# Third phase of the graph layer: block pipeline stretched from two rounds to three, with the PSUM banks, `ya` copy and step slots rearranged

A Trainium2 kernel in raw Bass, reviewed for correctness before it was run.

## The reference

~~~python
import numpy as np
import jax
import jax.numpy as jnp
def _softmax(x, axis=-1):
    return jax.nn.softmax(x, axis=axis)
def _gelu(x):
    return jax.nn.gelu(x, approximate=True)
def _silu(x):
    return jax.nn.silu(x)
def _sigmoid(x):
    return jax.nn.sigmoid(x)
def _layernorm(x, axis=-1, eps=1e-05):
    m = jnp.mean(x, axis=axis, keepdims=True)
    v = jnp.var(x, axis=axis, keepdims=True)
    return (x - m) / jnp.sqrt(v + eps)
def _scatter_add(tgt, idx, src, axis=0):
    return tgt.at[idx].add(src)
def _segment_sum(src, seg, n):
    return jax.ops.segment_sum(src, seg, n)
kernel_name = 'mk_gps_d1_gnn_r8_81b1bc'
def setup_inputs(seed: int=0):
    np.random.seed(seed)
    _w = jnp.asarray
    def _rec_inputs():
        import jax
        import jax.numpy as jnp
        _gk = jax.random.key(seed)
        x = -0.0002117 + 1 * jax.random.normal(jax.random.fold_in(_gk, 1), (12500, 256), jnp.float32)
        src = jax.random.randint(jax.random.fold_in(_gk, 2), (200000,), 0, 12500, jnp.int32)
        dst = jax.random.randint(jax.random.fold_in(_gk, 3), (200000,), 0, 12500, jnp.int32)
        _o = jnp.argsort(dst, stable=True)
        src = src[_o]
        dst = dst[_o]
        edge_weight = jax.random.uniform(jax.random.fold_in(_gk, 12), (200000,), jnp.float32, 0.0, 1)
        return (x, src, dst, edge_weight)
    x, src, dst, edge_weight = _rec_inputs()
    def _L0_gnn_setup():
        import jax, jax.numpy as jnp
        import numpy as np
        N_NODES = 12500
        key = jax.random.key(seed)
        k = jax.random.split(key, 7)
        N, E, F_IN, F_OUT = (N_NODES, 400000, 256, 256)
        stdv = 1.0 / np.sqrt(F_OUT)
        return {'x': jax.random.normal(k[0], (N, F_IN), dtype=jnp.float32), 'edge_row': jax.random.randint(k[1], (E,), 0, N, dtype=jnp.int32), 'edge_col': jax.random.randint(k[2], (E,), 0, N, dtype=jnp.int32), 'edge_val': jax.random.uniform(k[3], (E,), dtype=jnp.float32), 'weight': jax.random.uniform(k[4], (F_IN, F_OUT), dtype=jnp.float32, minval=-stdv, maxval=stdv), 'learnable_diag': 0.01 * jax.random.normal(k[5], (F_IN,), dtype=jnp.float32), 'bias': jax.random.uniform(k[6], (F_OUT,), dtype=jnp.float32, minval=-stdv, maxval=stdv)}
    _L0_gnn_all = _L0_gnn_setup()
    _L0_gnn_in = {k: v for k, v in _L0_gnn_all.items() if k in ('weight', 'learnable_diag', 'bias')}
    del _L0_gnn_all
    def _L0_mix_setup():
        import jax, jax.numpy as jnp
        import numpy as np
        HEADS = 8
        DIM_HEAD = 64
        EPS = 1e-05
        def _inst_norm_lastdim(t):
            mu = jnp.mean(t, axis=-1, keepdims=True)
            var = jnp.mean(jnp.square(t - mu), axis=-1, keepdims=True)
            return (t - mu) * jax.lax.rsqrt(var + EPS)
        key = jax.random.key(seed)
        k1, k2, k3, k4 = jax.random.split(key, 4)
        b, n, dim = (4, 1024, 256)
        inner = HEADS * DIM_HEAD
        x = jax.random.normal(k1, (b, n, dim), dtype=jnp.float32)
        Wqkv = jax.random.normal(k2, (3 * inner, dim), dtype=jnp.float32) * (1.0 / np.sqrt(dim))
        Wout = jax.random.normal(k3, (dim, inner), dtype=jnp.float32) * (1.0 / np.sqrt(inner))
        bout = jax.random.normal(k4, (dim,), dtype=jnp.float32) * 0.01
        return {'x': x, 'Wqkv': Wqkv, 'Wout': Wout, 'bout': bout}
    _L0_mix_all = _L0_mix_setup()
    _L0_mix_in = {k: v for k, v in _L0_mix_all.items() if k in ('Wqkv', 'Wout', 'bout')}
    del _L0_mix_all
    def _L0_ffn_setup():
        import jax, jax.numpy as jnp
        import numpy as np
        DIM = 256
        H = 8
        D = 64
        G = 64
        INNER = H * D
        SCALE = D ** (-0.5)
        key = jax.random.key(seed)
        ks = jax.random.split(key, 12)
        B, N = (4, 2048)
        x = jax.random.normal(ks[0], (B, N, DIM), dtype=jnp.float32)
        s = lambda fan_in: 1.0 / np.sqrt(fan_in)
        W_fx = jax.random.normal(ks[1], (DIM, INNER), dtype=jnp.float32) * s(DIM)
        b_fx = jnp.zeros((INNER,), dtype=jnp.float32)
        W_x = jax.random.normal(ks[2], (DIM, INNER), dtype=jnp.float32) * s(DIM)
        b_x = jnp.zeros((INNER,), dtype=jnp.float32)
        A = jax.random.normal(ks[3], (G, D), dtype=jnp.float32)
        Q, _ = jnp.linalg.qr(A.T)
        W_slice = Q[:, :G].astype(jnp.float32)
        b_slice = jnp.zeros((G,), dtype=jnp.float32)
        W_q = jax.random.normal(ks[4], (D, D), dtype=jnp.float32) * s(D)
        W_k = jax.random.normal(ks[5], (D, D), dtype=jnp.float32) * s(D)
        W_v = jax.random.normal(ks[6], (D, D), dtype=jnp.float32) * s(D)
        W_out = jax.random.normal(ks[7], (INNER, DIM), dtype=jnp.float32) * s(INNER)
        b_out = jnp.zeros((DIM,), dtype=jnp.float32)
        temperature = jnp.ones((1, H, 1, 1), dtype=jnp.float32) * 0.5
        return {'x': x, 'W_fx': W_fx, 'b_fx': b_fx, 'W_x': W_x, 'b_x': b_x, 'W_slice': W_slice, 'b_slice': b_slice, 'W_q': W_q, 'W_k': W_k, 'W_v': W_v, 'W_out': W_out, 'b_out': b_out, 'temperature': temperature}
    _L0_ffn_all = _L0_ffn_setup()
    _L0_ffn_in = {k: v for k, v in _L0_ffn_all.items() if k in ('W_fx', 'b_fx', 'W_x', 'b_x', 'W_slice', 'b_slice', 'W_q', 'W_k', 'W_v', 'W_out', 'b_out', 'temperature')}
    del _L0_ffn_all
    return {'x': x, 'src': src, 'dst': dst, 'edge_weight': edge_weight, 'L0_gnn_weight': _L0_gnn_in['weight'], 'L0_gnn_learnable_diag': _L0_gnn_in['learnable_diag'], 'L0_gnn_bias': _L0_gnn_in['bias'], 'L0_mix_Wqkv': _L0_mix_in['Wqkv'], 'L0_mix_Wout': _L0_mix_in['Wout'], 'L0_mix_bout': _L0_mix_in['bout'], 'L0_ffn_W_fx': _L0_ffn_in['W_fx'], 'L0_ffn_b_fx': _L0_ffn_in['b_fx'], 'L0_ffn_W_x': _L0_ffn_in['W_x'], 'L0_ffn_b_x': _L0_ffn_in['b_x'], 'L0_ffn_W_slice': _L0_ffn_in['W_slice'], 'L0_ffn_b_slice': _L0_ffn_in['b_slice'], 'L0_ffn_W_q': _L0_ffn_in['W_q'], 'L0_ffn_W_k': _L0_ffn_in['W_k'], 'L0_ffn_W_v': _L0_ffn_in['W_v'], 'L0_ffn_W_out': _L0_ffn_in['W_out'], 'L0_ffn_b_out': _L0_ffn_in['b_out'], 'L0_ffn_temperature': _L0_ffn_in['temperature']}
def reference(x, src, dst, edge_weight, L0_gnn_weight, L0_gnn_learnable_diag, L0_gnn_bias, L0_mix_Wqkv, L0_mix_Wout, L0_mix_bout, L0_ffn_W_fx, L0_ffn_b_fx, L0_ffn_W_x, L0_ffn_b_x, L0_ffn_W_slice, L0_ffn_b_slice, L0_ffn_W_q, L0_ffn_W_k, L0_ffn_W_v, L0_ffn_W_out, L0_ffn_b_out, L0_ffn_temperature):
    import jax
    import jax.numpy as jnp
    def _L0_gnn_ref(x, edge_row, edge_col, edge_val, weight, learnable_diag, bias):
        import jax, jax.numpy as jnp
        import numpy as np
        N_NODES = 12500
        gathered = edge_val[:, None] * x[edge_col]
        e1 = jax.ops.segment_sum(gathered, edge_row, num_segments=N_NODES)
        e2 = e1 * (learnable_diag + 1.0)
        e4 = x - e2
        out = e4 @ weight + bias
        return out
    def _L0_mix_ref(x, Wqkv, Wout, bout):
        import jax, jax.numpy as jnp
        import numpy as np
        HEADS = 8
        DIM_HEAD = 64
        EPS = 1e-05
        def _inst_norm_lastdim(t):
            mu = jnp.mean(t, axis=-1, keepdims=True)
            var = jnp.mean(jnp.square(t - mu), axis=-1, keepdims=True)
            return (t - mu) * jax.lax.rsqrt(var + EPS)
        b, n, dim = x.shape
        qkv = jnp.einsum('bnc,fc->bnf', x, Wqkv)
        q, k, v = jnp.split(qkv, 3, axis=-1)
        def to_heads(t):
            return t.reshape(b, n, HEADS, DIM_HEAD).transpose(0, 2, 1, 3)
        q, k, v = (to_heads(q), to_heads(k), to_heads(v))
        k = _inst_norm_lastdim(k)
        v = _inst_norm_lastdim(v)
        dots = jnp.einsum('bhnd,bhne->bhde', k, v)
        out = jnp.einsum('bhnd,bhde->bhne', q, dots) / n
        out = out.transpose(0, 2, 1, 3).reshape(b, n, HEADS * DIM_HEAD)
        return jnp.einsum('bnf,cf->bnc', out, Wout) + bout
    def _L0_ffn_ref(x, W_fx, b_fx, W_x, b_x, W_slice, b_slice, W_q, W_k, W_v, W_out, b_out, temperature):
        import jax, jax.numpy as jnp
        import numpy as np
        DIM = 256
        H = 8
        D = 64
        G = 64
        INNER = H * D
        SCALE = D ** (-0.5)
        B, N, _ = x.shape
        fx_mid = (x @ W_fx + b_fx).reshape(B, N, H, D).transpose(0, 2, 1, 3)
        x_mid = (x @ W_x + b_x).reshape(B, N, H, D).transpose(0, 2, 1, 3)
        temp = jnp.clip(temperature, 0.1, 5.0)
        slice_weights = jax.nn.softmax((x_mid @ W_slice + b_slice) / temp, axis=-1)
        slice_norm = slice_weights.sum(axis=2)
        slice_token = jnp.einsum('bhnc,bhng->bhgc', fx_mid, slice_weights)
        slice_token = slice_token / (slice_norm[..., None] + 1e-05)
        q = slice_token @ W_q
        k = slice_token @ W_k
        v = slice_token @ W_v
        attn = jax.nn.softmax(jnp.einsum('bhgc,bhkc->bhgk', q, k) * SCALE, axis=-1)
        out_slice = jnp.einsum('bhgk,bhkc->bhgc', attn, v)
        out_x = jnp.einsum('bhgc,bhng->bhnc', out_slice, slice_weights)
        out_x = out_x.transpose(0, 2, 1, 3).reshape(B, N, INNER)
        return out_x @ W_out + b_out
    xn = _layernorm(x, axis=-1)
    x = x + _L0_gnn_ref(xn, src, dst, edge_weight, L0_gnn_weight, L0_gnn_learnable_diag, L0_gnn_bias) + _L0_mix_ref(xn[None], L0_mix_Wqkv, L0_mix_Wout, L0_mix_bout)[0]
    x = x + _L0_ffn_ref(_layernorm(x, axis=-1)[None], L0_ffn_W_fx, L0_ffn_b_fx, L0_ffn_W_x, L0_ffn_b_x, L0_ffn_W_slice, L0_ffn_b_slice, L0_ffn_W_q, L0_ffn_W_k, L0_ffn_W_v, L0_ffn_W_out, L0_ffn_b_out, L0_ffn_temperature)[0]
    return x
_drawn_inputs = setup_inputs
def setup_inputs(seed=0):
    import zlib
    import numpy as np
    out = dict(_drawn_inputs(seed))
    spreads = {'L0_ffn_b_fx': (0.0, 0.1),
     'L0_ffn_b_x': (0.0, 0.8),
     'L0_ffn_b_slice': (0.0, 0.8),
     'L0_ffn_b_out': (0.0, 0.1),
     'L0_ffn_temperature': (0.5, 0.6)}
    factors = {'L0_gnn_learnable_diag': 7.472,
     'L0_mix_bout': 8.0,
     'L0_ffn_W_fx': 3.091,
     'L0_ffn_W_x': 8.0,
     'L0_ffn_W_slice': 8.0,
     'L0_ffn_W_q': 8.0,
     'L0_ffn_W_k': 8.0}
    for name, (base, spread) in spreads.items():
        noise = np.random.default_rng([zlib.crc32(name.encode()), seed]).standard_normal(out[name].shape)
        drawn = base * np.exp(spread * noise) if base else spread * noise
        out[name] = jnp.asarray(drawn.astype(out[name].dtype))
    for name, factor in factors.items():
        out[name] = (out[name] * factor).astype(out[name].dtype)
    return out
~~~

## The kernel before

This version passed the check below.

Parts that the change does not touch are left out, as marked.

~~~python
from contextlib import ExitStack
import concourse.bass as bass
from concourse import mybir
F32 = mybir.dt.float32
BF16 = mybir.dt.bfloat16
I32 = mybir.dt.int32
ALU = mybir.AluOpType
ACT = mybir.ActivationFunctionType
AX = mybir.AxisListType
P = 128
N, D = 12500, 256
E = 200000
H, DH, G = 8, 64, 64
INNER = H * DH
NPAIR = H // 2
NBLK = -(-N // P)
LAST = N - (NBLK - 1) * P
NPAD = NBLK * P
EPS = 1e-5
KC = D // P
GC = 4
GU = 4
NGRP = NBLK * GU
ECOL = NGRP * GC
EFULL = E // P
NBK = NBLK + 1
NLO = 8
NHI = -(-NBK // NLO)
CG = 8
TMAX = (E + NBLK * (P - 1)) // P
RT = -(-TMAX // NBLK)
NTILE = NBLK * RT
NT = -(-TMAX // P) * P
NTX = NT + 2 * RT
LAG = 2
assert (ECOL * P - E) // P + 1 + TMAX <= NTX and NTILE + RT <= NTX
assert ECOL >= EFULL + 1 and ECOL % (2 * CG) == 0
class Chain:
    def __init__(self, engine, sem):
        self.engine, self.sem, self.n = engine, sem, 0
    def __call__(self, instruction):
        self.n += 1
        instruction.then_inc(self.sem, 1)
        self.engine.wait_ge(self.sem, self.n)
def split_rows(link, vec, out, rows, masks, t1, t2, acc):
    n = rows.shape[1]
# ... lines 47 to 55 left out
def gps_layer(nc, x, src, dst, edge_weight, gnn_w, gnn_diag, gnn_b, wqkv, wqkv_t, wout_t, bout,
              w_fx, b_fx, w_x_t, b_x, w_slice, b_slice, w_q, w_k, w_v, w_out, b_out, temp, out):
    with ExitStack() as ctx:
        def allocator(stack):
            def sb(name, shape, dt=F32):
                return stack.enter_context(nc.sbuf_tensor(name, shape, dt))
            def ps(name, shape, dt=F32):
                return stack.enter_context(nc.psum_tensor(name, shape, dt))
            return sb, ps
        def sem(name):
            return ctx.enter_context(nc.semaphore(name))
        def sems(name, n):
            return [sem(f"{name}{k}") for k in range(n)]
        xn_d = nc.dram_tensor("xn_table", (NPAD, D), F32).ap()
        xnt_d = nc.dram_tensor("xn_transposed", (NBLK, P, D), F32).ap()
        rec_d = nc.dram_tensor("sorted_edges", (NTX * P, 4), F32).ap()
        tb_d = nc.dram_tensor("tile_blocks", (NTX,), I32).ap()
        swt_d = nc.dram_tensor("slice_weights_t", (NBLK, P, INNER), F32).ap()
# ... lines 74 to 87 left out
        def row_of(t):
            return big[:, bass.ds(t, 1), :].rearrange("p a b -> p (a b)")
        edges = ExitStack()
        esb, _ = allocator(edges)
# ... lines 92 to 96 left out
        phase = ExitStack()
        sb, ps = allocator(phase)
        NCG = ECOL // CG
        CB = 14
        NCB = NCG // CB
        assert NCB * CB == NCG and NCB % 2 == 0
        srci = sb("srci", [P, ECOL], I32)
        dsti = sb("dsti", [P, ECOL], I32)
# ... lines 105 to 128 left out
        tbi = sb("tbi", [P, NT // P], I32)
        pc2 = ps("pc2", [CG * NHI, CG, NLO])
        pcnt = ps("pcnt", [P, NHI, NLO])
        a_src = sem("a_src")
        a_rest = sem("a_rest")
# ... lines 134 to 148 left out
        NPOOL = 15
        zfull = NTX * 4 // 512
        with nc.Block() as block:
            @block.sync
            def _(sp):
# ... lines 154 to 170 left out
            def _(pool):
# ... lines 172 to 178 left out
                number(tno[:, :], NT // P, NT // P)
                pool.iota(limit[:, :], pattern=[[RT, NBLK]], base=RT * LAG, channel_multiplier=0,
                          allow_small_or_imprecise_dtypes=True).then_inc(a_pool, 1)
                pool.memset(onesb[:, :], 1.0).then_inc(a_pool, 1)
# ... lines 183 to 217 left out
            def _(pe):
                pe.wait_ge(a_pool, NPOOL)
                pe.wait_ge(a_zero, 1)
                nc.tensor.matmul(pc2[:, :, :], onesb[:, 0:CG * NHI], ohz[:, :].rearrange("p (c l) -> p c l", l=NLO),
                                 start=True, stop=False, skip_group_check=True)
                with pe.Fori(0, NCB // 2) as i:
                    for par in range(2):
                        pe.wait_ge(a_oh, 4 * i + 2 * par + 2)
# ... lines 226 to 233 left out
            def _(dve):
# ... lines 235 to 244 left out
                dve.wait_ge(a_pool, NPOOL)
                with dve.Fori(0, NCB // 2) as i:
                    for par in range(2):
                        dve.wait_ge(a_ohfree[par], i)
# ... lines 249 to 275 left out
                link(nc.vector.tensor_tensor(over[:, :], incl[:, 0:NBLK], limit[:, :], ALU.is_gt))
                with nc.allow_low_precision(reason="0 or 1"):
                    link(nc.vector.tensor_reduce(apart[:, :], over[0:1, :], AX.X, ALU.max))
                dve.wait_ge(a_rest, 64)
# ... lines 280 to 287 left out
        phase = ExitStack()
        sb, ps = allocator(phase)
        iob_b = iob[:, :].unsqueeze(1).to_broadcast(oh_shape)
        wkv = sb("wkv", [P, KC, 2 * INNER])
# ... lines 292 to 314 left out
        at = sb("at", [P, NPAIR, D])
        pr = ps("pr", [P, 2, 512])
        pt = ps("pt", [P, 512])
        pkv = ps("pkv", [P, 2, 512])
        pdots = ps("pdots", [P, 512])
        ptr = ps("ptr", [P, 512])
        def ranks(k):
            return pr[:, k, 0:GC * NBK].rearrange("p (c b) -> p c b", b=NBK)
        b_wkv = sem("b_wkv")
        b_chain = sem("b_chain")
# ... lines 325 to 359 left out
        b_m = sem("b_m")
        with nc.Block() as block:
            @block.sync
            def _(sp):
                def stores(i):
# ... lines 365 to 367 left out
                    sp.dma_start(xnt_d[bass.ds(i, 1), :, :].rearrange("o p f -> (o p) f"),
                                 xnt[:, :, :].rearrange("p c n -> p (c n)")).then_inc(b_xst, 16)
                with sp.Fori(0, NBLK - 1) as i:
                    sp.wait_ge(b_xn, i)
                    sp.dma_start(xs[:, :], x[bass.ds(i * P, P), :]).then_inc(b_xs, 16)
# ... lines 373 to 379 left out
            def _(pool):
                with pool.Fori(1, NBLK + 1) as turn:
                    for u in range(GU):
                        pool.wait_ge(a_zrec, 16)
# ... lines 384 to 392 left out
            def _(act):
# ... lines 394 to 397 left out
                act.wait_ge(b_total, 1)
                nc.scalar.copy(base[:, 0, :], pt[:, 0:NBK]).then_inc(b_base, 1)
                with act.Fori(0, NBLK) as i:
                    def stage_records(u):
                        act.wait_ge(b_scat[u], 16 * GC * i)
                        nc.scalar.copy(recs[:, u, :, :], rec[:, bass.ds((i * GU + u) * GC, GC), :]
                                       ).then_inc(b_rec[u], 1)
                    def copy_total(u):
                        act.wait_ge(b_total, i * GU + u + 2)
                        nc.scalar.copy(base[:, (u + 1) % 2, :], pt[:, 0:NBK]).then_inc(b_base, 1)
                    stage_records(0)
                    act.wait_ge(b_var, i + 1)
# ... lines 410 to 415 left out
                    act.wait_ge(b_xst, 16 * i)
                    nc.scalar.copy(xnt[:, :, :].rearrange("p c n -> p (c n)"), ptr[:, 0:D]).then_inc(b_xnt, 1)
                    copy_total(1)
                    nc.scalar.copy(row_of(i), zer[:, 0:D]).then_inc(b_big, 1)
                    act.wait_ge(b_kv, i + 1)
                    act.wait_ge(b_ss, i)
# ... lines 422 to 424 left out
                    act.wait_ge(b_dots, i)
                    nc.scalar.copy(ksb[:, :], pkv[:, 0, :]).then_inc(b_k, 1)
                    stage_records(2)
                    copy_total(2)
# ... lines 429 to 433 left out
            def _(pe):
                nc.tensor.matmul(pt[:, 0:NBK], ident[:, :], base0[:, :], start=True, stop=False,
                                 skip_group_check=True).then_inc(b_total, 1)
                nc.tensor.matmul(pdots[:, :], ident[:, :], zer[:, :], start=True, stop=False, skip_group_check=True)
                with pe.Fori(0, NBLK) as i:
                    def rank(u):
                        par, k = u % 2, u // 2
# ... lines 441 to 457 left out
                    for c in range(KC):
                        last = nc.tensor.transpose(ptr[:, c * P:(c + 1) * P], xnb[:, c * P:(c + 1) * P], ident[:, :])
                    last.then_inc(b_tr, 1)
                    rank(1)
# ... lines 462 to 481 left out
                for j in range(NPAIR):
                    pe.wait_ge(b_ats, j)
                    nc.tensor.matmul(ptr[:, 0:D], ndots[:, j, :], wq[:, j, :], start=True, stop=True).then_inc(b_at, 1)
                pe.wait_ge(b_ats, NPAIR)
                for c in range(KC):
# ... lines 487 to 491 left out
            def _(dve):
# ... lines 493 to 503 left out
                centre_weights()
                with dve.Fori(0, NBLK) as i:
                    def place(u):
                        par, k = u % 2, u // 2
# ... lines 508 to 511 left out
                        dve.wait_ge(b_scat[u], 16 * GC * i)
                        with nc.allow_low_precision(reason="one whole number below 2^24 among zeros"):
                            nc.vector.tensor_reduce(pos[:, u, :], prod[:, par, :, :], AX.X, ALU.add
                                                    ).then_inc(b_pos[u], 1)
# ... lines 516 to 564 left out
                for j in range(NPAIR):
                    dve.wait_ge(b_at, j + 1)
                    nc.vector.tensor_copy(at[:, j, :], ptr[:, 0:D]).then_inc(b_ats, 1)
                dve.wait_ge(b_m, 1)
                nc.vector.tensor_copy(wx1[:, 0, :], pkv[:, 0, 0:D])
# ... lines 570 to 576 left out
        phase = ExitStack()
        sb, ps = allocator(phase)
        NCH = NT // P
        gidx = sb("gidx", [P, NTX], I32)
# ... lines 581 to 586 left out
        zer = sb("zer_c", [P, INNER])
        first = ExitStack()
        fsb, _ = allocator(first)
        tl = fsb("tl", [P, NCH, P, 4])
        gw = fsb("gw", [P, KC, D])
# ... lines 592 to 613 left out
        CT = 7
        with nc.Block() as block:
            @block.sync
            def _(sp):
# ... lines 618 to 623 left out
            def _(act):
                act.dma_start(gw[:, :, :], gnn_w.rearrange("(c p) n -> p c n", p=P)).then_inc(c_w, 16)
                with nc.allow_non_contiguous_dma("small columns"):
                    act.dma_start(diag[:, :], gnn_diag.rearrange("(c p) -> p c", p=P)).then_inc(c_w, 16)
                    act.dma_start(bxc[:, :], b_x.rearrange("(h d) -> d h", h=H)).then_inc(c_w, 16)
# ... lines 629 to 655 left out
            def _(dve):
# ... lines 657 to 668 left out
                link(nc.vector.tensor_scalar(tmp8[:, :], tmp8[:, :], 0.1, 5.0, ALU.max, ALU.min))
                link(nc.vector.reciprocal(rt8[:, :], tmp8[:, :]))
                dve.wait_ge(c_fold, 1)
                for c in range(KC):
                    nc.vector.tensor_tensor(wls[:, c, :].rearrange("p (h g) -> p h g", g=G),
                                            pls[:, c, :].rearrange("p (h g) -> p h g", g=G),
                                            rt8[:, :].unsqueeze(2).to_broadcast([P, H, G]), ALU.mult)
                link(nc.vector.tensor_tensor(r1[:, 0, :], pbl[:, :], r1[:, 0, :], ALU.add))
                b3_ = r1[:, 0, :].rearrange("p (h g) -> p h g", g=G)
                link(nc.vector.tensor_tensor(b3_, b3_, rt8[0:3, :].unsqueeze(2).to_broadcast([3, H, G]), ALU.mult))
                link(nc.vector.tensor_tensor(r2[:, 0, :], r2[:, 0, :], r2[:, 1, :], ALU.add))
                for parts, r in ((bl_3, r1), (b1_3, r2), (b2_3, r3)):
                    split_rows(link, nc.vector, parts[:, :], r[:, 0, :], ident, r[:, 1, :], r[:, 2, :], r[:, 3, :])
                for c in range(NCH):
                    dve.wait_ge(c_tr, c + 1)
                    for f, t in enumerate((gidx, place_c, weight_c)):
                        nc.vector.tensor_copy(t[:, c * P:(c + 1) * P], ptf[:, f, 0:P]).then_inc(c_ev, 1)
        first.close()
        p1.close()
        X = sb("X", [P, RT, D])
        ohw = sb("ohw", [P, RT, P])
        xr = sb("xr", [P, D])
        xt = sb("xt", [P, D])
        en = sb("en", [P, D])
        et = sb("et", [P, D])
        st6 = sb("st6c", [P, 6])
        mv = sb("mvc", [P, 2])
        ve = sb("ve", [P, 1])
        sd = sb("sdc", [P, 1])
        iv = sb("iv", [P, 1])
        rs = sb("rsc", [P, 1])
        nm = sb("nm", [P, 1])
        ya = sb("ya", [P, D])
        yt = sb("yt", [P, D])
        mx = sb("mx", [P, H])
        sh = sb("sh", [P, H, G])
        ex = sb("ex", [P, H, G])
        sm = sb("sm", [P, H])
        rc = sb("rc", [P, H])
        sw = sb("sw", [P, H, G])
        swt = sb("swt", [P, INNER])
        NPB = 3
        pacc = ps("pacc", [P, NPB, 512])
        pxt = ps("pxt", [P, 512])
        pl = ps("pl", [P, 512])
        pS = ps("pS", [P, NPAIR, D])
        pn = ps("pn", [P, 512])
        ptr = pxt[:, 0:D]
        px = pxt[:, D:2 * D]
        HALF = [(0, (RT + 1) // 2), ((RT + 1) // 2, RT)]
        BANK = [u % NPB for u in range(RT)]
        assert all(BANK[u] != BANK[(u + 1) % RT] for u in range(RT))
        c_idx = sems("c_idx", 2)
        c_g = sems("c_g", RT)
        c_xfree = sems("c_xfree", RT)
        c_oh = sem("c_oh")
        c_acc = sem("c_acc")
        c_apart = sem("c_apart")
        d_x = sem("d_x")
        d_en = sem("d_en")
        d_tr = sem("d_tr")
        d_et = sem("d_et")
        d_mm = sem("d_mm")
        d_x1 = sem("d_x1")
        d_stat = sem("d_stat")
        d_var = sem("d_var")
        d_sd = sem("d_sd")
        d_iv = sem("d_iv")
        d_rs = sem("d_rs")
        d_ln = sem("d_ln")
        e_y = sem("e_y")
        e_yt = sem("e_yt")
        e_yts = sem("e_yts")
        e_log = sem("e_log")
        e_mx = sem("e_mx")
        e_sh = sem("e_sh")
        e_ex = sem("e_ex")
        e_inv = sem("e_inv")
        e_sw = sem("e_sw")
        e_swt = sem("e_swt")
        e_swts = sem("e_swts")
        e_S = sem("e_S")
        e_st = sem("e_st")
        def rounds(engine, gather, block_steps, first=0, at_end=None):
            def split(steps):
                return [[(slot % RT, f) for slot, f in steps if slot // RT == k] for k in range(2)]
            early, late = split(block_steps)
            end_early = split(at_end or block_steps)[0]
            def run(*parts):
                steps = [(slot, f, t) for part, t in parts for slot, f in part]
                for _, f, t in sorted(steps, key=lambda s: s[0]):
                    f(t)
            with engine.Fori(first, first + LAG) as i:
                run((gather, i))
            run((gather, first + LAG), (early, 0))
            flag = engine.value_load(apart[0:1, 0:1], min_val=0, max_val=1)
            with engine.If(flag == 0):
                with engine.Fori(first + LAG + 1, first + NBLK) as i:
                    t = i - (first + LAG)
                    run((gather, i), (late, t - 1), (early, t))
            with engine.Else():
                if gather:
                    with engine.Fori(first + LAG + 1, first + NBLK) as i:
                        run((gather, i))
                with engine.Fori(1, NBLK - LAG) as t:
                    run((late, t - 1), (early, t))
            with engine.Fori(NBLK - LAG, NBLK) as t:
                run((late, t - 1), (end_early, t))
            run((late, NBLK - 1))
        def b3(t):
            return t[:, :].unsqueeze(2).to_broadcast([P, H, G])
        with nc.Block() as block:
            @block.sync
            def _(sp):
                def load(t, rows_):
                    sp.wait_ge(d_mm, t)
                    sp.dma_start(xt[:, :], xnt_d[bass.ds(t, 1), :, :].rearrange("o p f -> (o p) f")).then_inc(d_x, 16)
                    if rows_ == P:
                        sp.dma_start(xr[:, :], x[bass.ds(t * P, P), :]).then_inc(d_x, 16)
                    else:
                        sp.dma_start(xr[0:rows_, :], x[N - rows_:N, :]).then_inc(d_x, 16)
                def store(t):
                    sp.wait_ge(e_swts, t + 1)
                    sp.dma_start(swt_d[bass.ds(t, 1), :, :].rearrange("o p f -> (o p) f"), swt[:, :]).then_inc(e_st, 16)
                load(0, P)
                with sp.Fori(1, NBLK - 1) as t:
                    load(t, P)
                    store(t - 1)
                load(NBLK - 1, LAST)
                store(NBLK - 2)
                store(NBLK - 1)
                sp.wait_ge(e_st, 16 * NBLK)
            @block.gpsimd
            def _(pool):
                def gather(u):
                    def step(turn):
                        pool.wait_ge(c_apart, 1)
                        for k, (q0, _) in enumerate(HALF):
                            if u == q0:
                                pool.wait_ge(c_idx[k], turn)
                        pool.wait_ge(c_xfree[u], turn)
                        pool.indirect_dma_start(out=X[:, u, :], out_offset=None, in_=xn_d,
                                                in_offset=bass.IndirectOffsetOnAxis(ap=idxs[:, u:u + 1], axis=0)
                                                ).then_inc(c_g[u], 16)
                    return step
                def stage(k, ahead):
                    q0, q1 = HALF[k]
                    def step(turn):
# ... lines 817 to 819 left out
                        pool.tensor_copy(idxs[:, q0:q1], gidx[:, bass.ds(r * RT + q0, q1 - q0)]).then_inc(c_idx[k], 1)
                    return step
                stage(0, 0)(1)
                rounds(pool, [(3.5, stage(1, 0)), (12.5, stage(0, 1))] + [(u, gather(u)) for u in range(RT)], [],
                       first=1)
            @block.scalar
            def _(act):
                def sums_out(t):
                    act.wait_ge(c_acc, (t + LAG) * RT + 1)
                    sums_of_block(t)
                def sums_out_at_end(t):
                    act.wait_ge(c_acc, NBLK * RT + 1)
                    sums_of_block(t)
                def sums_of_block(t):
                    act.wait_ge(d_tr, t)
                    act.wait_ge(c_apart, 1)
                    nc.scalar.copy(en[:, :], row_of(t)).then_inc(d_en, 1)
                def sums_t(t):
                    act.wait_ge(d_tr, t + 1)
                    act.wait_ge(d_mm, t)
                    nc.scalar.copy(et[:, :], ptr).then_inc(d_et, 1)
                def keep_x1(t):
                    act.wait_ge(d_mm, t + 1)
                    act.wait_ge(c_apart, 1)
                    nc.scalar.copy(row_of(t), px).then_inc(d_x1, 1)
                def root(t):
                    act.wait_ge(d_var, t + 1)
                    act.wait_ge(d_iv, t)
                    nc.scalar.activation(sd[:, :], ve[:, :], ACT.Sqrt).then_inc(d_sd, 1)
                def y_t(t):
                    act.wait_ge(e_yt, t + 1)
                    act.wait_ge(e_log, t)
                    nc.scalar.copy(yt[:, :], ptr).then_inc(e_yts, 1)
                def exponentials(t):
                    act.wait_ge(e_sh, t + 1)
                    act.wait_ge(e_sw, t)
                    nc.scalar.activation(ex[:, :, :], sh[:, :, :], ACT.Exp).then_inc(e_ex, 1)
                def weights_t(t):
                    act.wait_ge(e_swt, t + 1)
                    act.wait_ge(e_st, 16 * t)
                    nc.scalar.copy(swt[:, :], pl[:, :]).then_inc(e_swts, 1)
                rest = [(4, sums_t), (9, keep_x1), (12, root), (RT + 0.5, y_t), (RT + 6, exponentials),
                        (RT + 13.5, weights_t)]
                rounds(act, [], [(1, sums_out)] + rest, at_end=[(1, sums_out_at_end)] + rest)
            @block.tensor
            def _(pe):
                def tile(u):
                    def step(i):
                        pe.wait_ge(c_oh, i * RT + u + 1)
                        pe.wait_ge(c_acc, i * RT + u)
                        pe.wait_ge(c_g[u], 16 * (i + 1))
                        nc.tensor.matmul(pacc[:, BANK[u], 0:D], ohw[:, u, :], X[:, u, :], start=True, stop=True
                                         ).then_inc(c_xfree[u], 1)
                    return step
                def transpose_sums(t):
                    pe.wait_ge(d_en, t + 1)
                    pe.wait_ge(e_yts, t)
                    for c in range(KC):
                        last = nc.tensor.transpose(ptr[:, c * P:(c + 1) * P], en[:, c * P:(c + 1) * P], ident[:, :])
                    last.then_inc(d_tr, 1)
                def x1(t):
                    pe.wait_ge(e_y, t)
                    pe.wait_ge(d_et, t + 1)
                    pe.wait_ge(d_x1, t)
                    pe.wait_ge(d_stat, 2 * t)
                    nc.tensor.matmul(px, ones3[:, :], b1_3[:, :], start=True, stop=False)
                    pe.wait_ge(d_x, 32 * (t + 1))
                    nc.tensor.matmul(px, ident[:, :], xr[:, :], start=False, stop=False)
                    for c in range(KC):
                        nc.tensor.matmul(px, xt[:, c * P:(c + 1) * P], wx1[:, c, :], start=False, stop=False)
                    for c in range(KC):
                        last = nc.tensor.matmul(px, et[:, c * P:(c + 1) * P], wx1[:, KC + c, :],
                                                start=False, stop=(c == KC - 1))
                    last.then_inc(d_mm, 1)
                def transpose_y(t):
                    pe.wait_ge(e_y, t + 1)
                    pe.wait_ge(d_et, t + 1)
                    for c in range(KC):
                        last = nc.tensor.transpose(ptr[:, c * P:(c + 1) * P], ya[:, c * P:(c + 1) * P], ident[:, :])
                    last.then_inc(e_yt, 1)
                def logits(t):
                    pe.wait_ge(e_swts, t)
                    nc.tensor.matmul(pl[:, :], ones3[:, :], bl_3[:, :], start=True, stop=False)
                    pe.wait_ge(e_yts, t + 1)
                    for c in range(KC):
                        last = nc.tensor.matmul(pl[:, :], yt[:, c * P:(c + 1) * P], wls[:, c, :],
                                                start=False, stop=(c == KC - 1))
                    last.then_inc(e_log, 1)
                def slice_sums(t):
                    pe.wait_ge(e_sw, t + 1)
                    for j in range(NPAIR):
                        nc.tensor.matmul(pS[:, j, :], sw[:, 2 * j:2 * j + 2, :], ya[:, :],
                                         start=False, stop=False, skip_group_check=True)
                        last = nc.tensor.matmul(pn[:, j:j + 1], sw[:, 2 * j:2 * j + 2, :], mask[:, bass.ds(t, 1)],
                                                start=False, stop=False, skip_group_check=True)
                    last.then_inc(e_S, 1)
                def transpose_weights(t):
                    pe.wait_ge(e_sw, t + 1)
                    for j in range(NPAIR):
                        last = nc.tensor.transpose(pl[:, j * P:(j + 1) * P], sw[:, 2 * j:2 * j + 2, :], ident[:, :])
                    last.then_inc(e_swt, 1)
                for k in range(2):
                    nc.tensor.matmul(pS[:, 2 * k:2 * k + 2, :], ident[:, :], zer[:, :], start=True, stop=False,
                                     skip_group_check=True)
                nc.tensor.matmul(pn[:, 0:NPAIR], ident[:, :], zer[:, 0:NPAIR], start=True, stop=False,
                                 skip_group_check=True)
                for u in range(RT):
                    nc.tensor.sem_inc(c_xfree[u], 1)
                rounds(pe, [(u, tile(u)) for u in range(RT)],
                       [(3.5, transpose_sums), (6.5, x1), (16.5, transpose_y), (RT + 2, logits),
                        (RT + 10.5, slice_sums), (RT + 12.5, transpose_weights)])
            @block.vector
            def _(dve):
                def onehot(t, u):
                    nc.vector.tensor_scalar(ohw[:, u, :], ion[:, :], place_c[:, bass.ds(t, 1)],
                                            weight_c[:, bass.ds(t, 1)], ALU.is_equal, ALU.mult).then_inc(c_oh, 1)
                state = {}
                def blocks(u0, u1):
                    def step(i):
                        _, state["blocks"] = nc.values_load_multi_w_load_instructions(
                            tblk[0:1, bass.ds(i * RT + u0, u1 - u0)], engines=[mybir.EngineType.DVE],
                            min_val=0, max_val=NBLK - 1)
                        state["first"] = u0
                    return step
                def add(u):
                    def step(i):
                        to = row_of(state["blocks"][u - state["first"]])
                        dve.wait_ge(c_xfree[u], i + 2)
                        dve.wait_ge(c_acc, i * RT + u + 1)
                        nc.vector.tensor_tensor(to, pacc[:, BANK[u], 0:D], to, ALU.add).then_inc(c_acc, 1)
                        onehot((i + 1) * RT + u, u)
                    return step
                def stats(t):
                    dve.wait_ge(d_x1, t + 1)
                    nc.vector.bn_stats(st6[:, :], px).then_inc(d_stat, 1)
                def mean_var(t):
                    dve.wait_ge(d_stat, 2 * t + 1)
                    dve.wait_ge(c_apart, 1)
                    nc.vector.bn_aggr(mv[:, :], st6[:, :]).then_inc(d_stat, 1)
                def var_eps(t):
                    dve.wait_ge(d_stat, 2 * t + 2)
                    nc.vector.tensor_scalar(ve[:, :], mv[:, 1:2], EPS, None, ALU.add).then_inc(d_var, 1)
                def inverse(t):
                    dve.wait_ge(d_sd, t + 1)
                    nc.vector.reciprocal(iv[:, :], sd[:, :]).then_inc(d_iv, 1)
                def masked_rstd(t):
                    dve.wait_ge(d_iv, t + 1)
                    dve.wait_ge(e_y, t)
                    nc.vector.tensor_tensor(rs[:, :], iv[:, :], mask[:, bass.ds(t, 1)], ALU.mult).then_inc(d_rs, 1)
                def shift(t):
                    dve.wait_ge(d_rs, t + 1)
                    nc.vector.scalar_tensor_tensor(out=nm[:, :], in0=mv[:, 0:1], scalar=-1.0, in1=rs[:, :],
                                                   op0=ALU.mult, op1=ALU.mult).then_inc(d_ln, 1)
                def normalise(t):
                    dve.wait_ge(d_ln, t + 1)
                    dve.wait_ge(e_S, t)
                    nc.vector.tensor_scalar(ya[:, :], px, rs[:, :], nm[:, :], ALU.mult, ALU.add).then_inc(e_y, 1)
                lg = pl[:, :].rearrange("p (h g) -> p h g", g=G)
                def maxima(t):
                    dve.wait_ge(e_log, t + 1)
                    nc.vector.tensor_reduce(mx[:, :], lg, AX.X, ALU.max).then_inc(e_mx, 1)
                def shifted(t):
                    dve.wait_ge(e_mx, t + 1)
                    dve.wait_ge(e_ex, t)
                    nc.vector.tensor_tensor(sh[:, :, :], lg, b3(mx), ALU.subtract).then_inc(e_sh, 1)
                def exp_sums(t):
                    dve.wait_ge(e_ex, t + 1)
                    nc.vector.tensor_reduce(sm[:, :], ex[:, :, :], AX.X, ALU.add).then_inc(e_inv, 1)
                def inverses(t):
                    dve.wait_ge(e_inv, 2 * t + 1)
                    nc.vector.reciprocal(rc[:, :], sm[:, :]).then_inc(e_inv, 1)
                def slice_weights(t):
                    dve.wait_ge(e_inv, 2 * t + 2)
                    dve.wait_ge(e_swt, t)
                    nc.vector.tensor_tensor(sw[:, :, :], ex[:, :, :], b3(rc), ALU.mult).then_inc(e_sw, 1)
                nc.vector.sem_inc(c_apart, 1)
                nc.vector.sem_inc(c_acc, 1)
                for u in range(RT):
                    onehot(u, u)
                mid = RT // 2
                rounds(dve, [(-0.5, blocks(0, mid)), (mid - 0.5, blocks(mid, RT))] + [(u, add(u)) for u in range(RT)],
                       [(9.1, stats), (10, mean_var), (11, var_eps), (13.2, inverse), (14.1, masked_rstd), (14.3, shift), (15.1, normalise),
                        (RT + 3.5, maxima), (RT + 4.5, shifted), (RT + 7.5, exp_sums), (RT + 8.5, inverses),
                        (RT + 9.1, slice_weights)])
                dve.wait_ge(e_S, NBLK)
                nc.vector.tensor_copy(sfx[:, :, :], pS[:, :, :])
                nc.vector.tensor_copy(snorm[:, :], pn[:, 0:NPAIR])
        phase.close()
        phase = ExitStack()
        sb, ps = allocator(phase)
        wfx = sb("wfx", [P, KC, INNER])
        bfx = sb("bfx", [P, INNER])
        wo = sb("wo", [P, NPAIR, D])
        w2 = sb("w2", [P, 3, P])
        st_ = sb("st_", [P, KC, P])
        tok = sb("tok", [P, P])
        tb2 = sb("tb2", [P, P])
        den = sb("den", [P, NPAIR])
        rden = sb("rden", [P, NPAIR])
        tt = sb("tt", [P, P])
        qt = sb("qt", [P, 3, P])
        am = sb("am", [P, G])
        mxf = sb("mxf", [P, 1])
        smf = sb("smf", [P, 1])
        rcf = sb("rcf", [P, 1])
        ab = sb("ab", [P, P])
        abt = sb("abt", [P, P])
        vw = sb("vw", [P, D])
        pa = ps("pa", [P, 512])
        pb = ps("pb", [P, 512])
        pc = ps("pc", [P, 512])
        f_w = sem("f_w")
        f_z = sem("f_z")
        f_pe = sem("f_pe")
        f_chain = sem("f_chain")
        f_exp = sem("f_exp")
        f_sh = sem("f_sh")
        with nc.Block() as block:
# ... lines 1038 to 1048 left out
            TURNS = 7
# ... lines 1050 to 1127 left out
        phase = ExitStack()
        sb, ps = allocator(phase)
        NB4 = 4
        st4 = sb("st4", [P, NB4, INNER])
        ob = sb("ob", [P, 2, D])
        po = ps("po", [P, 2, 512])
        g_l = sems("g_l", NB4)
        g_mm = sem("g_mm")
        g_o = sem("g_o")
        g_st = sems("g_st", 2)
        NG4 = NBLK // NB4
        with nc.Block() as block:
            @block.sync
            def _(sp):
# ... lines 1142 to 1144 left out
                for q in range(NB4):
                    load(q, q)
                with sp.Fori(0, NG4 - 1) as i:
                    for q in range(NB4):
                        sp.wait_ge(g_mm, i * NB4 + q + 1)
# ... lines 1150 to 1154 left out
            def _(pool):
                def store(t, par, n, rows_):
                    pool.wait_ge(g_o, n)
                    pool.wait_ge(g_l[0], 16)
                    if rows_ == P:
                        pool.dma_start(out[bass.ds(t * P, P), :], ob[:, par, :]).then_inc(g_st[par], 16)
                    else:
                        pool.dma_start(out[N - rows_:N, :], ob[0:rows_, par, :]).then_inc(g_st[par], 16)
                with pool.Fori(0, NBLK // 2 - 1) as i:
                    for par in range(2):
                        store(2 * i + par, par, 2 * i + par + 1, P)
# ... lines 1166 to 1169 left out
            def product(pe, t, q, n):
                pe.wait_ge(g_o, t - 1) if not isinstance(t, int) or t > 1 else None
                nc.tensor.matmul(po[:, q % 2, 0:D], ones3[:, :], b2_3[:, :], start=True, stop=False)
                pe.wait_ge(g_l[q], n)
# ... lines 1174 to 1178 left out
            def _(pe):
                for q in range(NB4):
                    product(pe, q, q, 16)
                with pe.Fori(1, NG4) as i:
                    for q in range(NB4):
                        product(pe, i * NB4 + q, q, 16 * (i + 1))
# ... lines 1185 to 1187 left out
            def _(dve):
                with dve.Fori(0, NBLK // 2) as i:
                    for par in range(2):
                        t = 2 * i + par
# ... lines 1192 to 1197 left out
def kernel(**inputs):
    import numpy as np
    import concourse.bacc as bacc
    from concourse.bass_utils import run_bass_kernel_spmd
    a = {k.replace("L0_", ""): np.asarray(v) for k, v in inputs.items()}
# ... lines 1203 to 1214 left out
    aps = [nc.dram_tensor(k, v.shape, mybir.dt.from_np(v.dtype), kind="ExternalInput").ap() for k, v in arrays.items()]
    out = nc.dram_tensor("out_x", (N, D), F32, kind="ExternalOutput").ap()
    gps_layer(nc, *aps, out)
    r = run_bass_kernel_spmd(nc, [arrays], core_ids=[0])
    return r.results[0]["out_x"]
~~~

## The change

The change gives each 128-row block three rounds of slots instead of two, so that the layernorm, the logits and the slice weights of successive blocks overlap more with the edge gather and scatter. `ptr` and `px` each get their own PSUM bank, paid for by reducing `pacc` from three banks to two with a stricter wait where the bank repeats. A second buffer `yb` holds the normalised rows for `slice_sums`, so that `normalise` may refill `ya` earlier. `rounds` now runs `s0`, `s1` and `s2` of three consecutive blocks in one round and drains them at the end.

~~~diff
--- before.py
+++ after.py
@@ -698,27 +698,26 @@
         iv = sb("iv", [P, 1])
         rs = sb("rsc", [P, 1])
         nm = sb("nm", [P, 1])
         ya = sb("ya", [P, D])
+        yb = sb("yb", [P, D])
         yt = sb("yt", [P, D])
         mx = sb("mx", [P, H])
         sh = sb("sh", [P, H, G])
         ex = sb("ex", [P, H, G])
         sm = sb("sm", [P, H])
         rc = sb("rc", [P, H])
         sw = sb("sw", [P, H, G])
         swt = sb("swt", [P, INNER])
-        NPB = 3
+        NPB = 2
         pacc = ps("pacc", [P, NPB, 512])
-        pxt = ps("pxt", [P, 512])
+        ptr = ps("ptrc", [P, 512])[:, 0:D]
+        px = ps("px", [P, 512])[:, 0:D]
         pl = ps("pl", [P, 512])
         pS = ps("pS", [P, NPAIR, D])
         pn = ps("pn", [P, 512])
-        ptr = pxt[:, 0:D]
-        px = pxt[:, D:2 * D]
         HALF = [(0, (RT + 1) // 2), ((RT + 1) // 2, RT)]
         BANK = [u % NPB for u in range(RT)]
-        assert all(BANK[u] != BANK[(u + 1) % RT] for u in range(RT))
         c_idx = sems("c_idx", 2)
         c_g = sems("c_g", RT)
         c_xfree = sems("c_xfree", RT)
         c_oh = sem("c_oh")
@@ -736,8 +735,9 @@
         d_iv = sem("d_iv")
         d_rs = sem("d_rs")
         d_ln = sem("d_ln")
         e_y = sem("e_y")
+        e_yb = sem("e_yb")
         e_yt = sem("e_yt")
         e_yts = sem("e_yts")
         e_log = sem("e_log")
         e_mx = sem("e_mx")
@@ -749,33 +749,37 @@
         e_swts = sem("e_swts")
         e_S = sem("e_S")
         e_st = sem("e_st")
         def rounds(engine, gather, block_steps, first=0, at_end=None):
-            def split(steps):
-                return [[(slot % RT, f) for slot, f in steps if slot // RT == k] for k in range(2)]
-            early, late = split(block_steps)
-            end_early = split(at_end or block_steps)[0]
+            def part(steps, k):
+                return [(slot - k * RT, f) for slot, f in steps if k * RT <= slot < (k + 1) * RT]
+            s0, s1, s2 = [part(block_steps, k) for k in range(3)]
+            end0 = part(at_end or block_steps, 0)
             def run(*parts):
                 steps = [(slot, f, t) for part, t in parts for slot, f in part]
                 for _, f, t in sorted(steps, key=lambda s: s[0]):
                     f(t)
             with engine.Fori(first, first + LAG) as i:
                 run((gather, i))
-            run((gather, first + LAG), (early, 0))
             flag = engine.value_load(apart[0:1, 0:1], min_val=0, max_val=1)
             with engine.If(flag == 0):
-                with engine.Fori(first + LAG + 1, first + NBLK) as i:
+                run((gather, first + LAG), (s0, 0))
+                run((gather, first + LAG + 1), (s1, 0), (s0, 1))
+                with engine.Fori(first + LAG + 2, first + NBLK) as i:
                     t = i - (first + LAG)
-                    run((gather, i), (late, t - 1), (early, t))
+                    run((gather, i), (s2, t - 2), (s1, t - 1), (s0, t))
             with engine.Else():
                 if gather:
-                    with engine.Fori(first + LAG + 1, first + NBLK) as i:
+                    with engine.Fori(first + LAG, first + NBLK) as i:
                         run((gather, i))
-                with engine.Fori(1, NBLK - LAG) as t:
-                    run((late, t - 1), (early, t))
+                run((s0, 0))
+                run((s1, 0), (s0, 1))
+                with engine.Fori(2, NBLK - LAG) as t:
+                    run((s2, t - 2), (s1, t - 1), (s0, t))
             with engine.Fori(NBLK - LAG, NBLK) as t:
-                run((late, t - 1), (end_early, t))
-            run((late, NBLK - 1))
+                run((s2, t - 2), (s1, t - 1), (end0, t))
+            run((s2, NBLK - 2), (s1, NBLK - 1))
+            run((s2, NBLK - 1))
         def b3(t):
             return t[:, :].unsqueeze(2).to_broadcast([P, H, G])
         with nc.Block() as block:
             @block.sync
@@ -853,28 +857,31 @@
                 def exponentials(t):
                     act.wait_ge(e_sh, t + 1)
                     act.wait_ge(e_sw, t)
                     nc.scalar.activation(ex[:, :, :], sh[:, :, :], ACT.Exp).then_inc(e_ex, 1)
+                def copy_y(t):
+                    act.wait_ge(e_y, t + 1)
+                    act.wait_ge(e_S, t)
+                    nc.scalar.copy(yb[:, :], ya[:, :]).then_inc(e_yb, 1)
                 def weights_t(t):
                     act.wait_ge(e_swt, t + 1)
                     act.wait_ge(e_st, 16 * t)
                     nc.scalar.copy(swt[:, :], pl[:, :]).then_inc(e_swts, 1)
-                rest = [(4, sums_t), (9, keep_x1), (12, root), (RT + 0.5, y_t), (RT + 6, exponentials),
-                        (RT + 13.5, weights_t)]
+                rest = [(4.5, sums_t), (8.5, keep_x1), (13, root), (RT + 12, y_t), (2 * RT + 0.5, exponentials),
+                        (2 * RT + 0.7, copy_y), (2 * RT + 10.5, weights_t)]
                 rounds(act, [], [(1, sums_out)] + rest, at_end=[(1, sums_out_at_end)] + rest)
             @block.tensor
             def _(pe):
                 def tile(u):
                     def step(i):
                         pe.wait_ge(c_oh, i * RT + u + 1)
-                        pe.wait_ge(c_acc, i * RT + u)
+                        pe.wait_ge(c_acc, i * RT + u + (1 if BANK[u] == BANK[u - 1] else 0))
                         pe.wait_ge(c_g[u], 16 * (i + 1))
                         nc.tensor.matmul(pacc[:, BANK[u], 0:D], ohw[:, u, :], X[:, u, :], start=True, stop=True
                                          ).then_inc(c_xfree[u], 1)
                     return step
                 def transpose_sums(t):
                     pe.wait_ge(d_en, t + 1)
-                    pe.wait_ge(e_yts, t)
                     for c in range(KC):
                         last = nc.tensor.transpose(ptr[:, c * P:(c + 1) * P], en[:, c * P:(c + 1) * P], ident[:, :])
                     last.then_inc(d_tr, 1)
                 def x1(t):
@@ -892,9 +899,8 @@
                                                 start=False, stop=(c == KC - 1))
                     last.then_inc(d_mm, 1)
                 def transpose_y(t):
                     pe.wait_ge(e_y, t + 1)
-                    pe.wait_ge(d_et, t + 1)
                     for c in range(KC):
                         last = nc.tensor.transpose(ptr[:, c * P:(c + 1) * P], ya[:, c * P:(c + 1) * P], ident[:, :])
                     last.then_inc(e_yt, 1)
                 def logits(t):
@@ -906,10 +912,11 @@
                                                 start=False, stop=(c == KC - 1))
                     last.then_inc(e_log, 1)
                 def slice_sums(t):
                     pe.wait_ge(e_sw, t + 1)
+                    pe.wait_ge(e_yb, t + 1)
                     for j in range(NPAIR):
-                        nc.tensor.matmul(pS[:, j, :], sw[:, 2 * j:2 * j + 2, :], ya[:, :],
+                        nc.tensor.matmul(pS[:, j, :], sw[:, 2 * j:2 * j + 2, :], yb[:, :],
                                          start=False, stop=False, skip_group_check=True)
                         last = nc.tensor.matmul(pn[:, j:j + 1], sw[:, 2 * j:2 * j + 2, :], mask[:, bass.ds(t, 1)],
                                                 start=False, stop=False, skip_group_check=True)
                     last.then_inc(e_S, 1)
@@ -925,10 +932,10 @@
                                  skip_group_check=True)
                 for u in range(RT):
                     nc.tensor.sem_inc(c_xfree[u], 1)
                 rounds(pe, [(u, tile(u)) for u in range(RT)],
-                       [(3.5, transpose_sums), (6.5, x1), (16.5, transpose_y), (RT + 2, logits),
-                        (RT + 10.5, slice_sums), (RT + 12.5, transpose_weights)])
+                       [(3.5, transpose_sums), (6, x1), (RT + 11, transpose_y), (RT + 13, logits),
+                        (2 * RT + 8, slice_sums), (2 * RT + 9.4, transpose_weights)])
             @block.vector
             def _(dve):
                 def onehot(t, u):
                     nc.vector.tensor_scalar(ohw[:, u, :], ion[:, :], place_c[:, bass.ds(t, 1)],
@@ -971,9 +978,10 @@
                     nc.vector.scalar_tensor_tensor(out=nm[:, :], in0=mv[:, 0:1], scalar=-1.0, in1=rs[:, :],
                                                    op0=ALU.mult, op1=ALU.mult).then_inc(d_ln, 1)
                 def normalise(t):
                     dve.wait_ge(d_ln, t + 1)
-                    dve.wait_ge(e_S, t)
+                    dve.wait_ge(e_yts, t)
+                    dve.wait_ge(e_yb, t)
                     nc.vector.tensor_scalar(ya[:, :], px, rs[:, :], nm[:, :], ALU.mult, ALU.add).then_inc(e_y, 1)
                 lg = pl[:, :].rearrange("p (h g) -> p h g", g=G)
                 def maxima(t):
                     dve.wait_ge(e_log, t + 1)
@@ -997,11 +1005,11 @@
                 for u in range(RT):
                     onehot(u, u)
                 mid = RT // 2
                 rounds(dve, [(-0.5, blocks(0, mid)), (mid - 0.5, blocks(mid, RT))] + [(u, add(u)) for u in range(RT)],
-                       [(9.1, stats), (10, mean_var), (11, var_eps), (13.2, inverse), (14.1, masked_rstd), (14.3, shift), (15.1, normalise),
-                        (RT + 3.5, maxima), (RT + 4.5, shifted), (RT + 7.5, exp_sums), (RT + 8.5, inverses),
-                        (RT + 9.1, slice_weights)])
+                       [(10, stats), (11, mean_var), (12, var_eps), (16, inverse), (16.6, masked_rstd),
+                        (RT + 0.6, shift), (RT + 2, normalise), (RT + 15.7, maxima), (RT + 16.6, shifted),
+                        (2 * RT + 4, exp_sums), (2 * RT + 5, inverses), (2 * RT + 6, slice_weights)])
                 dve.wait_ge(e_S, NBLK)
                 nc.vector.tensor_copy(sfx[:, :, :], pS[:, :, :])
                 nc.vector.tensor_copy(snorm[:, :], pn[:, 0:NPAIR])
         phase.close()
~~~

## The check

The check is the build for the chip, then a run in the instruction-level simulator with its race detector on. The run must end, and the outputs must be finite and agree with the reference within bounds. The ways it can end:

A. it passes
B. a data race: two accesses to the same memory (SBUF, PSUM or DRAM) that nothing orders, a PSUM bank conflict among them
C. a semaphore race: a wait that different increments can meet, or an increment or clear that is not ordered with a wait and can change what the wait sees
D. deadlock or hang: instructions wait on each other for ever, whether the build finds the cycle, the simulator stops, or the run times out
E. NaN or inf turns up in an output or on the way
F. wrong values: finite, but they differ from the reference by more than the check allows
G. a read of memory that was never written or still holds another tile's data, or an access out of bounds
H. the build refuses the kernel: no space, an operand or instruction that the hardware rules do not allow, or a check of the builder such as low-precision accumulation
I. the chip stops the program with an error

## The review, before the run

Constants: NBLK = 98, TMAX = 1659, RT = 17, LAG = 2.

**Round coverage.** With flag 0, `s0` runs for block 0, then 1, then 2..95 in the loop, then 96 and 97. `s1` trails by one and `s2` by two, and the last two `run` calls finish `s1` of 97 and `s2` of 96 and 97. The Else branch covers the same blocks, and gather turns total 98 either way. Safe.

**PSUM space.** 2 + 1 + 1 + 1 + 2 + 1 = 8 banks. `yb` adds 1 KiB per partition; a rough sum of the visible tensors is near 185 KiB, under the roughly 208 KiB that the Trainium skill's SBUF page gives as usable.

**`pacc`.** After add m, `c_acc` is m + 2. The wait for `i * RT + u` therefore means add m-2 is done, which frees the bank when two alternate. At u = 0, BANK[16] = BANK[0] = 0, and the extra 1 waits for add m-1. The initial `sem_inc(c_acc, 1)` lets turn 0 start. Safe.

**`ptr`.** `transpose_sums(t)` lost its `e_yts` wait. However, `logits(t-2)` came earlier on PE and waited for `e_yts` ≥ t-1. `transpose_y(t-1)` follows `x1(t)`, which waited for `d_et` ≥ t+1. Safe.

**`px`.** `x1(t)` waits for `e_y` ≥ t, `d_x1` ≥ t and `d_stat` ≥ 2t, so all readers of block t-1 are done. `stats` waits for `keep_x1`, so ACT and DVE do not share the bank at one time. Safe.

**`ya`, `yb`, `yt`.** `normalise(t)` waits for `e_yts` ≥ t and `e_yb` ≥ t, covering both readers of `ya`. `copy_y(t)` waits for `e_S` ≥ t, and `slice_sums(t)` waits for `e_yb` ≥ t+1. `y_t` waits for `e_log` ≥ t. Safe.

**`pl`, `sw`, `ex`, statistics.** PE alternates `transpose_weights(t-1)` and `logits(t)`, with `e_swts` between them. `sw` is held by `e_swt`. `mv` and `rs` are held through `e_y`. Safe.

**SP queue against the new slots.** This deserves the least trust. The sync program is unchanged: in its loop `load(t, P)` is followed by `store(t - 1)`. The store begins with `sp.wait_ge(e_swts, t + 1)`, in terms of its own argument. SP issues in order, so `load(2)` cannot be issued until `store(0)` has seen `e_swts` ≥ 1, which means `weights_t(0)` is done.

Before the change `weights_t` sat at RT + 13.5, so block 0's weights were finished in round 1, ahead of `x1(2)` in round 2. Now `weights_t` is at 2·RT + 10.5 and `transpose_weights` at 2·RT + 9.4. Block 0's copies of both run in round 2, beside `s0` of block 2.

Round 2 sorted on PE is, up to `transpose_weights(0)`: tiles 0..3, `transpose_sums(2)` at slot 3.5, tiles 4..6, `x1(2)` at slot 6, tiles 7 and 8, `slice_sums(0)` at 8, tile 9, `transpose_weights(0)` at 9.4. `x1(2)` has `pe.wait_ge(d_x, 32 * (t + 1))`, that is 96. Only loads 0 and 1 have been issued, so `d_x` stops at 64.

The cycle closes as follows:
- PE in `x1(2)` waits for `load(2)`.
- SP stands in `store(0)` waiting for `e_swts` ≥ 1.
- `weights_t(0)` on ACT waits for `e_swt` ≥ 1.
- That comes from `transpose_weights(0)`, which is behind `x1(2)` on PE.

ACT closes a second cycle: `keep_x1(2)` at slot 8.5 waits for `d_mm` ≥ 3 and precedes `weights_t(0)` at 10.5. DVE then stalls at add 7, because tile 7 is behind `x1(2)`.

The Else branch has the same order in `Fori(2, NBLK - LAG)`, so the value of `apart` makes no difference. Nothing in the diff moves the store later on SP or to another queue. Two loads would have to run ahead of each store.

**Earlier failures.** Rounds 0 and 1 need only loads 0 and 1. The orderings above hold there, so no race comes first. No arithmetic changed.

Chances: A 3%, B 2%, C 1%, D 90%, E 0.5%, F 1%, G 0.5%, H 1.5%, I 0.5%.

Forecast: D

## The result

The version deadlocked.

~~~text
DeadlockException: Deadlock detected!
simulate(): machine quiescent with 25 timeline(s) still parked — deadlock:
  core 0 I-1510: parked on SemWait { wait: SyncWait { sync_type: semaphore, id: 200, ant_name: Some("c_xfree7"), wait_mode: sem_ge_reg, wait_value: None, wait_reg: Some("Pool_Pool_rounds_fori_1445_i_snap_1448") }, receive_overhead_ns: 8 }
  core 0 I-1813: parked on SemWait { wait: SyncWait { sync_type: semaphore, id: 217, ant_name: Some("d_mm"), wait_mode: sem_ge_reg, wait_value: None, wait_reg: Some("Activation_tmp_1807") }, receive_overhead_ns: 4 }
  core 0 I-2368: parked on DeviceAcquire { device: Engine { engine: PE, component: WAIT_STAGE }, role: OTHER, parts: DeviceParts { mask: 65535, mode: 0 } }
  core 0 I-2368: parked on SemWait { wait: SyncWait { sync_type: semaphore, id: 213, ant_name: Some("d_x"), wait_mode: sem_ge_reg, wait_value: None, wait_reg: Some("PE_tmp_2365") }, receive_overhead_ns: 29 }
  core 0 I-2369: parked on DeviceAcquire { device: Engine { engine: PE, component: WAIT_STAGE }, role: OTHER, parts: DeviceParts { mask: 65535, mode: 0 } }
  core 0 I-2370: parked on DeviceAcquire { device: Engine { engine: PE, component: WAIT_STAGE }, role: OTHER, parts: DeviceParts { mask: 65535, mode: 0 } }
  core 0 I-2371: parked on DeviceAcquire { device: Engine { engine: PE, component: WAIT_STAGE }, role: OTHER, parts: DeviceParts { mask: 65535, mode: 0 } }
  core 0 I-2372: parked on DeviceAcquire { device: Engine { engine: PE, component: WAIT_STAGE }, role: OTHER, parts: DeviceParts { mask: 65535, mode: 0 } }
  core 0 I-2374: parked on DeviceAcquire { device: Engine { engine: PE, component: WAIT_STAGE }, role: OTHER, parts: DeviceParts { mask: 65535, mode: 0 } }
  core 0 I-4261: parked on SemWait { wait: SyncWait { sync_type: semaphore, id: 200, ant_name: Some("c_xfree7"), wait_mode: sem_ge_reg, wait_value: None, wait_reg: Some("DVE_tmp_4090") }, receive_overhead_ns: 11 }
  core 0 I-5808: parked on SemWait { wait: SyncWait { sync_type: semaphore, id: 236, ant_name: Some("e_swts"), wait_mode: sem_ge_reg, wait_value: None, wait_reg: Some("SP_SP___fori_1041_i_snap_1044") }, receive_overhead_ns: 0 }
  Core 0: SP waits for ACT, ACT waits for PE, PE waits for SP.
  The program has branches, so an instruction said to be still to come may never run.
  Core 0: SP is stuck at I-5808 (FusedRegOps, just before kernel.py:796): e_swts (Sem236) is 0 and must be >= 1. ACT I-1819 (TensorCopy, kernel.py:868) would add 1, but comes 3 instructions after I-1813, where ACT is stuck; 4 more instructions would add to it.
[cut]
~~~

## The repair

A later version passed the same check. Against the failing version:

~~~diff
--- before.py
+++ after.py
@@ -788,25 +788,26 @@
                     sp.wait_ge(d_mm, t)
                     sp.dma_start(xt[:, :], xnt_d[bass.ds(t, 1), :, :].rearrange("o p f -> (o p) f")).then_inc(d_x, 16)
                     if rows_ == P:
                         sp.dma_start(xr[:, :], x[bass.ds(t * P, P), :]).then_inc(d_x, 16)
                     else:
                         sp.dma_start(xr[0:rows_, :], x[N - rows_:N, :]).then_inc(d_x, 16)
                 def store(t):
                     sp.wait_ge(e_swts, t + 1)
                     sp.dma_start(swt_d[bass.ds(t, 1), :, :].rearrange("o p f -> (o p) f"), swt[:, :]).then_inc(e_st, 16)
-                load(0, P)
-                with sp.Fori(1, NBLK - 1) as t:
+                with sp.Fori(0, 3) as t:
                     load(t, P)
-                    store(t - 1)
+                with sp.Fori(3, NBLK - 1) as t:
+                    load(t, P)
+                    store(t - 3)
                 load(NBLK - 1, LAST)
-                store(NBLK - 2)
-                store(NBLK - 1)
+                with sp.Fori(NBLK - 4, NBLK) as t:
+                    store(t)
                 sp.wait_ge(e_st, 16 * NBLK)
             @block.gpsimd
             def _(pool):
                 def gather(u):
                     def step(turn):
                         pool.wait_ge(c_apart, 1)
                         for k, (q0, _) in enumerate(HALF):
                             if u == q0:
                                 pool.wait_ge(c_idx[k], turn)
~~~

## Why

The fault is the sync program, which the change left alone, combined with the new slots.

**SP order.** SP runs `load(0, P)`, then trips of `load(t, P)` followed by `store(t - 1)`. `store` begins with `sp.wait_ge(e_swts, t + 1)` in its own argument. In the first trip, t = 1, SP issues load 1 and then waits in `store(0)` for `e_swts` ≥ 1. Load 2 comes in the next trip, behind that wait. Each load adds 32 to `d_x`, so `d_x` reaches 64.

**Old slots.** `transpose_weights` sat at RT + 12.5 and `weights_t` at RT + 13.5, so block 0's weights were copied one round after its `early` steps. That is the round of `x1(1)`, which needs only load 1. `store(0)` could finish before `x1(2)` was reached.

**New slots.** `(2 * RT + 9.4, transpose_weights)` and `(2 * RT + 10.5, weights_t)` put block 0's weights in the round that also runs `s0` of block 2.

- On PE the order in that round is `x1(2)` at 6, after tile 6 by the stable sort, then tile 7, tile 8, `slice_sums(0)` at 8, tile 9 and `transpose_weights(0)` at 9.4.
- On ACT it is `sums_t(2)` at 4.5, `keep_x1(2)` at 8.5, then `weights_t(0)` at 10.5.

**The cycle.** Each holder's missing instruction stands behind its own wait:

- PE waits in `x1(2)` for `d_x` ≥ 96. The load that would supply it is behind `store(0)` on SP.
- SP waits in `store(0)` for `e_swts` ≥ 1. `weights_t(0)` is behind `keep_x1(2)` on ACT.
- ACT waits in `keep_x1(2)` for `d_mm` ≥ 3. The increment is the last matmul of `x1(2)`, behind PE's wait.

The tool reports this: "SP waits for ACT, ACT waits for PE, PE waits for SP", with "e_swts (Sem236) is 0 and must be >= 1". That value fixes SP at t = 1. ACT is parked on `d_mm` and PE on `d_x`; the part of the message shown prints no numbers for these two. Load 1 satisfies `x1(1)`, which needs 64, so PE's wait must be the one in `x1(2)`.

DVE and Pool, both parked on `c_xfree7`, are consequences: tile 7 stands behind `x1(2)` on PE. The same waits show that the `flag == 0` branch was running. In the Else branch all tiles and adds would have finished before `x1(2)`. By the same counting the Else branch also deadlocks (not run).

**The repair.** Loads 0, 1 and 2 are issued first, and the loop then pairs `load(t, P)` with `store(t - 3)`. Load 2 now waits only for `d_mm` ≥ 2, so `x1(2)` can run.

In general load t+1 stands behind `store(t - 3)`. The weights for that store are copied in round t-1, two rounds before `x1(t+1)`. The reverse direction also holds: `weights_t(t)` waits for `store(t - 1)`, which, up to t = 95, stands behind load t+2. That load's own wait is for `x1(t+1)`, which is one round earlier, and the last store ahead of it, `store(t - 2)`, needs weights copied two rounds earlier.

The tail makes the counts whole. The loop ends with store 93, and `Fori(NBLK - 4, NBLK)` does stores 94 to 97, giving 98 in all for `16 * NBLK`. Every line of the repair belongs to the reordering, and no semaphore or buffer guard changed. It is a cure, and the later version passed.

By the count, `store(t - 2)` would also break the cycle (not run). Why three was used instead is not settled by the evidence.

## On a chip

It would hang on a chip as well, because three in-order instruction streams each wait on a semaphore that another can raise only after its own wait. This rests on the code and on the Trainium skill's page "Debugging Trainium Hangs", which lists an unsatisfiable set of semaphore waits as a cause of hangs; it was not run on a chip.

## The review in hindsight

The review was right. The deciding step was to compare the unchanged sync program with the new slots: "Only loads 0 and 1 have been issued, so `d_x` stops at 64", set against the 96 that `x1(2)` needs. It also foresaw that DVE would stall at add 7, and the run shows DVE parked on `c_xfree7`.

One detail of where the engines stopped differs. Its first cycle goes through `weights_t(0)` waiting for `e_swt`. That dependency is real and closes a cycle too, but ACT never got there. `keep_x1(2)` at 8.5 comes before `weights_t(0)` at 10.5, and the tool finds ACT parked on `d_mm`. The review gave this wait as well, as "a second cycle" with both slots named; it is the one the tool shows.

## What to carry to other kernels

When pipeline steps move to a later round, recheck the queues that the change does not touch: a DMA queue that alternates loads and stores fixes how many blocks the loads may run ahead. For each store wait, find the round and slot of the step that satisfies it, and check that no load needed before that step, in that round or an earlier one, is queued behind the store. Then check the other direction, that the loads placed ahead of a store do not wait for work that itself needs that store.
